# A change to a kernel

A Trainium2 kernel in raw Bass. Each change is traced through the code before it is run; then its result is given, and at the end why.

## The inputs

The reference program's inputs, by name, type and shape:

~~~text
L0_attn_x: float32 [1, 1024, 512]
L0_attn_wq_a: float32 [128, 512]
L0_attn_q_a_ln_w: float32 [128]
L0_attn_wq_b: float32 [4096, 128]
L0_attn_wkv_a: float32 [96, 512]
L0_attn_kv_a_ln_w: float32 [32]
L0_attn_wkv_b: float32 [6144, 32]
L0_attn_wo: float32 [512, 4096]
L0_ffn_gate_w: int32 [1376, 512]
L0_ffn_gate_s: float32 [1]
L0_ffn_up_w: int32 [1376, 512]
L0_ffn_up_s: float32 [1]
L0_ffn_down_w: int32 [512, 1376]
L0_ffn_down_s: float32 [1]
L0_c: float32 [1, 512]
L0_wmod: float32 [512, 3072]
~~~

## The kernel

This version passes the check below. Parts that the changes do not touch are left out, as marked.

~~~python
import concourse.bass as bass
from concourse import mybir
from concourse.alu_op_type import AluOpType as ALU
from contextlib import ExitStack
import math
import numpy as np
F32 = mybir.dt.float32
F32R = mybir.dt.float32r
BF16 = mybir.dt.bfloat16
I32 = mybir.dt.int32
ACT = mybir.ActivationFunctionType
AX = mybir.AxisListType
P = 128
S, D, H = 1024, 512, 32
R, L, HALF = 128, 32, 32
NOPE, VD = 64, 128
I = 1376
G, HG = 8, 4
KR = 2 * HALF + L
MASK_ROWS = P - KR - 1
KD = D // P
NS = S // P
QB = 512
# ... lines 24 to 28 left out
MASKED = -1e30
STEPS = [(qb, kt) for qb in range(NQB) for kt in range((qb + 1) * QB // P)]
NSTEP = len(STEPS)
ADDS = [s for s in range(NSTEP) if STEPS[s][1] > 0]
NADD = len(ADDS)
# ... lines 34 to 59 stand in the diff
def mask_rows():
# ... lines 61 to 72 stand in the diff
    m = 0.1 * math.log(128.0) + 1.0
    return (NOPE + 2 * HALF) ** -0.5 * m * m
def width(s):
    qb, kt = STEPS[s]
    return min(QB, (qb + 1) * QB - kt * P)
# ... lines 78 to 85 left out
DIAGONALS = [s for s in range(NSTEP) if first_tile(s) == STEPS[s][1]]
# ... lines 87 to 91 left out
    after = [s + 1 if s in held else s for s in range(NSTEP)]
# ... lines 93 to 100 left out
class Signals:
    def __init__(self, sem):
# ... lines 103 to 114 left out
        self.tr, self.hi, self.lo = sem("h_turned"), sem("h_high"), sem("h_low")
        self.pj, self.ss, self.rt, self.inv = sem("projected"), sem("squares"), sem("rms_roots"), sem("rms_inverse")
        self.rk, self.vr = sem("key_products"), sem("values_kept")
        self.cr, self.kr, self.t2 = sem("latents_read"), sem("key_made"), sem("latents_turned")
        self.qh, self.ql = sem("latents_high"), sem("latents_low")
# ... lines 120 to 134 stand in the diff
        self.mh, self.gt = sem("fold_high"), sem("gate_floor")
        self.ah, self.al, self.y, self.yr, self.yg = (
            sem("attn_high"), sem("attn_low"), sem("products"), sem("products_gated"), sem("residual"))
# ... lines 138 to 143 left out
        self.hh, self.hl = sem("hidden_high"), sem("hidden_low")
# ... lines 145 to 147 left out
class Memory:
    def __init__(self, nc):
        self.nc = nc
        self.at = 16512
        take = self.take
        self.ident = take("ident", [P, P])
# ... lines 154 to 167 left out
        self.Q = take("Q", [P, 2, 2, NQB, HG, QB], F32R)
# ... lines 169 to 171 left out
        rest = self.at
        self.KH = take("KH", [P, S], F32R)
        self.KL = take("KL", [P, S], F32R)
        self.V = take("V", [P, NS, L])
        late = self.at
# ... lines 177 to 180 left out
        big = self.at
        self.PR = take("PR", [P, 3, HG, QB])
        self.RD = take("RD", [P, QB])
# ... lines 184 to 191 stand in the diff
        self.WK = take("WK", [P, HG // 2, 2 * L])
        self.WF = take("WF", [P, 3 * P])
        self.WH = take("WH", [P, 3 * P], F32R)
# ... lines 195 to 211 stand in the diff
        self.WAL = take("WAL", [P, KD, ROWS], F32R)
        self.bias = take("bias", [P, ROWS], F32R)
# ... lines 214 to 216 left out
        self.lnkv = take("lnkv", [P, L])
        self.squares = take("squares", [P, 2, R + L])
        self.ms = take("ms", [P, 2, 2])
        self.rms = take("rms", [P, 2, 2])
        self.qn = take("qn", [P, 2, R])
# ... lines 222 to 227 stand in the diff
        self.hL = [low_early[:, st] for st in range(NS // 2)] + [low_late[:, st] for st in range(NS // 2)]
        self.at = queries + 4 * 2 * S * HG
        self.x = take("x_in", [P, NS, D])
        self.hH = take("hH", [P, NS, KD, P], F32R)
        assert self.at <= queries + 4 * 4 * S * HG
        self.at = late
        late_mod = [take(f"late_mod{n}", [P, KD, D]) for n in range(2)]
        assert self.at <= big
        self.at = loaded
        self.WVF = take("WV", [P, 2 * D])
        self.floor = take("floor", [P, 2, D])
        assert self.at <= folded_end
        self.at = late
        self.WI = take("WI", [P, 2, 2, KD, P], I32)
        self.DI = take("DI", [P, 2, D], I32)
        self.at = rotated
# ... lines 244 to 246 left out
        self.at = big
# ... lines 248 to 250 left out
        self.at = big
        self.DH = take("DH", [P, NCH, D], F32R)
        self.DL = take("DL", [P, NCH, D], F32R)
        self.at = rest
# ... lines 255 to 280 left out
    def take(self, name, shape, dt=F32):
        size = 2 if dt == BF16 else 4
        for n in shape[1:]:
            size *= n
        offset = self.at
        self.at += (size + 31) // 32 * 32
        assert self.at <= 229344, name
        return self.nc.alloc_sbuf_tensor_at(name, shape, dt, offset=offset)
    def hidden_part(self, hl, b):
        whole = self.Q[:, b, hl].rearrange("p f h q -> p (f h q)")
        lo = whole.shape[1] // 2 if b == 0 else 0
        return whole[:, lo:lo + NCH * P].rearrange("p (c n) -> p c n", n=P)
    def key_parts(self, b):
        return self.key[:, b].rearrange("p (n c) -> p c n", c=3)
    def slot(self, s):
        qb, kt = STEPS[s]
        return self.SUM[qb] if kt == 0 else self.PR[:, ADDS.index(s) % 2]
    def out_of(self, g, qb):
        return self.attn[:, g, qb * QB:(qb + 1) * QB]
QUERY_PLACES = [(0.10, ("w",), 0.8), (0.26, ("even", 0), 1.2),
                (0.29, ("odd", 0), 1.2), (0.34, ("lat", 0), 0.3), (0.36, ("low", 0), 0.9), (0.38, ("split", 0), 0.0),
# ... lines 302 to 319 stand in the diff
def window_table(w):
    places = []
    if w == G - 1:
        places += group_places(w, [(0.06 + 0.1 * m, ("fold", m), 1.3) for m in range(G)])
        places += group_places(w, [(0.3 + 0.3 * n, ("gate", n), 2.5) for n in range(2)])
        places += group_places(w, [(0.84 + 0.06 * st, ("high", st), 0.0) for st in range(2)])
        places += group_places(w, [(0.40 + 0.10 * d, ("mod", 2, d), 0.6) for d in range(KD)])
    else:
        places += group_places(w + 1, maxima_places(0.03, 0.76))
        if w < G - 2:
            places += group_places(w + 2, QUERY_PLACES)
# ... lines 331 to 333 left out
    places.sort(key=lambda x: x[0])
    table = []
    free = 0.0
    for n in range(NUNIT):
        place = (n + 1) / NUNIT
        for ago, s in SUMS[n]:
            if s in ADDS:
                free = max(free, place) + (HG * width(s) / 960 + 0.07) / WINDOW_US
        names = []
        while places and (n == NUNIT - 1 or max(places[0][0], free - SLACK) <= place):
            _, name, busy = places.pop(0)
            names.append(name)
            free = max(free, place) + busy / WINDOW_US
# ... lines 347 to 365 left out
FIRST_QUERIES = [[(kind, 0, hf) for kind in ("even", "odd", "lat", "low", "split")] for hf in range(2)]
FIRST_QUERIES[1].remove(("low", 0, 1))
FIRST_QUERIES[1].insert(3, ("w", 1))
MOD_STEPS = [("modstep", 0, n, k) for n in range(2) for k in range(KD)]
# ... lines 370 to 386 stand in the diff
RINGS = ((5, 6, 7), (3, 4, 5, 6, 7))
FIRST_BANK = 3
def side_turns():
    order = sum(INPUT_STEPS.values(), []) + FIRST_QUERIES[1] + FIRST_MAXIMA
# ... lines 391 to 393 left out
    order.append(("den", G - 1, 1))
    return {key: n for n, key in enumerate(key for key in order if key[0] in BANKED)}
TURN = side_turns()
DEN0 = {w: TURN[("den", w, 0)] for w in range(G)}
DEN1 = {w: TURN[("den", w, 1)] for w in range(G)}
def side_banks():
    last, banks = {}, []
    wide = {TURN[key] for key in FIRST_MAXIMA if key[0] in BANKED}
    for turn in range(len(TURN) + 2):
        bank = min(RINGS[turn in wide], key=lambda b: (last.get(b, -1), b))
        last[bank] = turn
# ... lines 405 to 407 left out
def bank_of(turn):
    return BANKS[turn]
# ... lines 410 to 415 left out
def freed(key):
    return uses(bank_of(TURN[key]), TURN[key]) + 1
def sp_program(nc, t, out, M, S_):
    sp = nc.sync
    def wait_free(engine, key):
        engine.wait_ge(S_.free[bank_of(TURN[key]) - FIRST_BANK], freed(key))
# ... lines 422 to 432 left out
    def send_queries(g, hf):
# ... lines 434 to 437 left out
        for h in range(HG):
            sp.dma_start(M.Q[0:KR, g % 2, :, hf, h, :].bitcast(F32),
                         M.TQ[h * L:(h + 1) * L, :, :, cols].bitcast(F32)).then_inc(S_.q[hf][h], 16)
    def send_first(hf, hl):
# ... lines 442 to 445 left out
        else:
            sp.wait_ge(S_.tl, hf + 1)
            wait_free(sp, ("lat", 0, hf))
        for h in range(HG):
            sp.dma_start(M.Q[0:KR, 0, hl, hf, h, :].bitcast(F32),
                         M.TQ[h * L:(h + 1) * L, :, hl, cols].bitcast(F32)).then_inc(
                             S_.q[hf][h] if hl == 0 else S_.qr[hf], 16)
    def send_maxima(g):
        wait_free(sp, ("rows", g))
# ... lines 455 to 470 stand in the diff
        sp.dma_start(M.WO[m % 2], t["wo"][m].rearrange("p (h d) -> p h d", h=HG)).then_inc(S_.wo[m % 2], 16)
    def load_gates(ch):
# ... lines 473 to 482 left out
    for st in range(NS):
        sp.dma_start(M.x[:, st, :], xt[:, st, :]).then_inc(S_.x[st], 16)
        if st == 0:
            load_columns(1)
            sp.dma_start(M.WA[:], t["wa"]).then_inc(S_.wa, 16)
            sp.dma_start(M.mask_raw[KR:P], t["mask_rows"]).then_inc(S_.mr, 16)
        if st == 2:
            sp.dma_start(M.rope_k[:], t["rope_k"]).then_inc(S_.rope, 16)
            for dst, name in ((M.lnkv, "lnkv"), (M.lnq, "lnq"), (M.ffn_s, "ffn_s")):
                sp.dma_start(dst[:], t[name]).then_inc(S_.small, 16)
# ... lines 493 to 498 left out
    send_mask_rows(0, M.KL[KR:P, :], S_.mk)
    send_mask_rows(1, M.KH[KR:P, :], S_.mk)
    for hl in range(2):
        send_mask_rows(2 + hl, M.Q[KR:P, 0, hl].rearrange("p f h q -> p (f h q)"), S_.mk)
    load_weights(1)
# ... lines 504 to 509 stand in the diff
        if w < G - 2:
            load_weights(w + 2)
# ... lines 512 to 521 stand in the diff
            for hf in range(2):
                for h in range(HG):
# ... lines 524 to 550 left out
    sp.wait_ge(S_.nd, 16 * G)
    sp.wait_ge(S_.st[0], 16 * NS // 2)
    sp.wait_ge(S_.st[1], 16 * (NS // 2 + 1))
def pe_program(nc, M, PS, S_):
    pe = nc.tensor
    def mod_rows(n, k):
        if k == 0:
            pe.wait_ge(S_.wm[4 + n], 16)
            pe.wait_ge(S_.scb, 1)
            pe.wait_ge(S_.lo, NS)
        ins = pe.matmul(PS[:, n, :], M.scb[:, k, :], M.mod_r[n][:, k, :], start=(k == 0), stop=(k == KD - 1))
        if k == KD - 1:
            ins.then_inc(S_.gp, 1)
    def shift_projected():
        pe.wait_ge(S_.wa, 16)
        pe.wait_ge(S_.tw, 1)
        for k in range(KD):
            ins = pe.matmul(PS[:, 5, 0:ROWS], M.twice[:, k, :], M.WA[:, k, :], start=(k == 0), stop=(k == KD - 1))
        ins.then_inc(S_.m, 1)
    def turn_inputs(st):
        b = st % 2
        pe.wait_ge(S_.xn, st + 1)
        if st >= 2:
            pe.wait_ge(S_.lo, st - 1)
        for d in range(KD):
            ins = pe.transpose(PS[:, b, d * P:(d + 1) * P], M.x[:, st, d * P:(d + 1) * P], M.ident[:])
        ins.then_inc(S_.tr, 1)
    def project_inputs(st):
# ... lines 579 to 583 left out
        if st == 0:
            pe.wait_ge(S_.lo, 1)
# ... lines 586 to 588 left out
        for n, (h, w) in enumerate(terms):
            if n == (2 if st == 0 else 1):
                pe.wait_ge(S_.wal, 1)
            if st > 0 and n == 2:
                pe.wait_ge(S_.lo, st + 1)
# ... lines 594 to 597 left out
        ins = pe.matmul(PS[:, 2 + b, 0:ROWS], M.oner[:], M.bias[:], start=False, stop=True)
        ins.then_inc(S_.pj, 1)
    def turn_latents(st):
# ... lines 601 to 607 left out
        pe.transpose(half[0:KR, P:2 * P], M.key[:, b, :], M.ident[:]).then_inc(S_.t2, 1)
    def side_bank(turn):
        bank = bank_of(turn)
        if uses(bank, turn) > 0:
            pe.wait_ge(S_.free[bank - FIRST_BANK], uses(bank, turn))
        return PS[:, bank, :]
    def fold_nope(g):
        bank = side_bank(TURN[("w", g)])
        pe.wait_ge(S_.w, 48 * (g + 1))
        for n in range(HG // 2):
            ins = pe.matmul(bank[:, 2 * n * L:2 * (n + 1) * L], M.WN[:, n, :], M.WK[:, n, :], start=True, stop=True)
        ins.then_inc(S_.side, 1)
    def project_queries(kind, g, hf):
        block = ("even", "odd", "lat").index(kind)
        cols = slice(hf * 512, hf * 512 + 512)
        bank = side_bank(TURN[(kind, g, hf)])
        pe.wait_ge(S_.wl, g + 1)
        if g == 0:
            pe.wait_ge(S_.ql, NS // 2 * (hf + 1))
        for k, (w, q) in enumerate(((M.WH, M.QNH), (M.WL, M.QNH), (M.WH, M.QNL))):
# ... lines 628 to 645 stand in the diff
        for h in range(HG):
            ins = pe.matmul(bank[h * L:(h + 1) * L, :], M.ones[:], M.SUM[qb][:, h, :], start=True, stop=True)
        ins.then_inc(S_.side, 1)
    def fold_values(m):
        bank = side_bank(TURN[("fold", G - 1, m)])
        pe.wait_ge(S_.wv, 16)
        pe.wait_ge(S_.wo[m % 2], 16 * (m // 2 + 1))
        for h in range(HG):
            ins = pe.matmul(bank[h * L:(h + 1) * L, :], M.WV[:, m, h, :], M.WO[m % 2][:, h, :], start=True, stop=True)
        ins.then_inc(S_.side, 1)
    def side(key):
        kind, g = key[0:2]
        if kind == "w":
            fold_nope(g)
        elif kind in ("even", "odd", "lat"):
# ... lines 661 to 674 left out
    def scores(w, s, i):
        qb, kt = STEPS[s]
        e = FIRST_EXP[s] + i // 2
        turn = NEXP * w + e
        if i % 2 == 0 and turn >= 2:
            pe.wait_ge(S_.p, turn - 1)
        ks = slice(kt * P, (kt + 1) * P)
        q0 = (first_tile(s) + i) * P - qb * QB
        qs = slice(q0, q0 + P)
        dst = PS[:, 2 * (turn % 2) + i % 2, :]
        diagonal = i == 0 and s in DIAGONALS
        if diagonal and s == 0:
# ... lines 687 to 693 stand in the diff
        if s == 0 and i == 0:
            pe.wait_ge(S_.nd, 16 * (w + 1))
        rows = P if diagonal else KR + 1
        ins = pe.matmul(dst, M.KH[0:rows, ks], M.Q[0:rows, w % 2, 1, qb, :, qs], start=False, stop=True)
        if i + 1 == EXPS[e][1] + EXPS[e][2]:
            ins.then_inc(S_.sc, 1)
    def values(w, s):
        qb, kt = STEPS[s]
        wd = width(s)
        pe.wait_ge(S_.p, NEXP * w + LAST_EXP[s] + 1)
        if kt == 0 and 2 * w + qb > 0:
            pe.wait_ge(S_.o, 2 * w + qb)
        for h in range(HG):
            ins = pe.matmul(PS[h * L:(h + 1) * L, 4, QB - wd:QB], M.V[:, kt, :], M.slot(s)[:, h, 0:wd],
                            start=(kt == 0), stop=(kt == blocks_of(qb) - 1))
        ins.then_inc(S_.pv, 1)
# ... lines 710 to 712 left out
    turn_inputs(1)
    for st in range(NS + 1):
# ... lines 715 to 721 stand in the diff
        if st > 0:
            turn_latents(st - 1)
        for key in INPUT_STEPS.get(st, ()):
            side(key)
    for key in FIRST_QUERIES[1]:
        side(key)
    pe.wait_ge(S_.cr, NS)
    for key in FIRST_MAXIMA:
        if key == ("part", 0, 0):
            keep_busy(2, 3)
        if key == ("rows", 0):
# ... lines 733 to 739 left out
    for bank in RINGS[1][:2]:
        pe.wait_ge(S_.free[bank - FIRST_BANK], uses(bank, len(TURN)))
# ... lines 742 to 751 left out
    def product_term(st, n):
# ... lines 753 to 760 left out
        for g in range(G):
            ins = pe.matmul(PS[:, out_bank(st), :], a[:, b, g, :], w[:, g, :], start=(n == 0 and g == 0),
                            stop=(n == 2 and g == G - 1))
        if n == 2:
            ins.then_inc(S_.y, 1)
    def turn_hidden(st):
# ... lines 767 to 770 left out
        for d in range(KD):
            ins = pe.transpose(PS[:, 1 + 2 * b, d * P:(d + 1) * P], M.xn2[:, b, d * P:(d + 1) * P], M.ident[:])
        ins.then_inc(S_.tr2, 1)
    for bank in RINGS[0]:
        pe.wait_ge(S_.free[bank - FIRST_BANK], uses(bank, len(TURN) - 1))
# ... lines 776 to 788 left out
    def gate_or_up(ch, hf, w):
        b, m = ch % 2, P if ch < NC else IT
        for n, (a, h) in enumerate(((M.FH, M.h2H), (M.FL, M.h2H), (M.FH, M.h2L))):
            for k in range(KD):
                ins = pe.matmul(PS[0:m, 4 * b + 2 * w + hf, :], a[b][:, w, k, 0:m],
# ... lines 794 to 797 left out
    def down(st):
# ... lines 799 to 801 left out
        for rest, chunks in ((0, range(NC)), (1, (NC,))):
# ... lines 803 to 806 left out
            for n, (a, w) in enumerate(((M.HH, M.DH), (M.HL, M.DH), (M.HH, M.DL))):
                for ch in chunks:
                    ins = pe.matmul(PS[:, 4 + b, :], a[b][0:k, ch, :], w[0:k, ch, :],
# ... lines 810 to 820 left out
    for bank in RINGS[0]:
# ... lines 822 to 838 left out
def act_program(nc, t, M, PS, S_):
# ... lines 840 to 848 left out
    def weights_modulated():
        act.wait_ge(S_.wa, 16)
        act.wait_ge(S_.mc, 1)
        for k in range(KD):
            ins = act.activation(M.WAH[:, k, :], M.WA[:, k, :], ACT.Copy, scale=M.mod_col[:, 0, k:k + 1])
        ins.then_inc(S_.wah, 1)
# ... lines 855 to 858 left out
    def h_high(st):
        act.wait_ge(S_.tr, st + 1)
        act.activation(M.hH[:, st].rearrange("p k n -> p (k n)"), PS[:, st % 2, :], ACT.Copy).then_inc(S_.hi, 1)
    def roots(st):
        b = st % 2
        bank = PS[:, 2 + b, :]
        act.wait_ge(S_.pj, st + 1)
# ... lines 866 to 873 left out
    def latents_high(st):
# ... lines 875 to 879 left out
        act.activation(M.KH[0:KR, cols], half[0:KR, P:2 * P], ACT.Copy).then_inc(S_.qh, 1)
    def weights_high(g):
        turn = TURN[("w", g)]
# ... lines 883 to 887 left out
        act.activation(M.WF[:, 0:2 * P], M.WP[:], ACT.Copy, scale=M.lnq[:]).then_inc(S_.wf, 1)
        act.wait_ge(S_.side, turn + 1)
        act.activation(M.WF[:, 2 * P:3 * P], PS[:, bank_of(turn), 0:P], ACT.Copy, scale=M.lnq[:]).then_inc(
            S_.free[bank_of(turn) - FIRST_BANK], 1)
        act.wait_ge(S_.wf, g + 1)
        act.wait_ge(S_.free[bank_of(TURN[("w", g)]) - FIRST_BANK], freed(("w", g)))
        act.activation(M.WH[:], M.WF[:], ACT.Copy).then_inc(S_.wh, 1)
    def queries_copied(kind, g, hf):
        turn = TURN[(kind, g, hf)]
        act.wait_ge(S_.side, turn + 1)
        act.wait_ge(S_.tl, 2 * g + hf - (1 if (g, hf) == (1, 0) else 0))
        act.activation(M.RT[:, ("even", "odd").index(kind), :], PS[:, bank_of(turn), :], ACT.Copy).then_inc(
            S_.free[bank_of(turn) - FIRST_BANK], 1)
    def latent_high(g, hf):
        turn = TURN[("lat", g, hf)]
        cols = slice(hf * 512, hf * 512 + 512)
        if g > 0:
            for h in range(HG):
                act.wait_ge(S_.q[hf][h], 16 * g)
        if g == 1:
# ... lines 908 to 932 stand in the diff
            for h in range(HG):
                act.wait_ge(S_.q[hf][h], 16 * g)
# ... lines 935 to 937 left out
        act.activation(M.TQ[:, 0:2, 0, cols], M.RE2 if (g, hf) == (0, 1) else M.RE, ACT.Copy).then_inc(S_.th, 1)
    def side(key):
        if key[0] == "w":
            weights_high(key[1])
        elif key[0] in ("even", "odd") and key[1] in HANDED:
            queries_copied(key[0], key[1], key[2])
        elif key[0] == "lat":
# ... lines 945 to 956 stand in the diff
        act.wait_ge(S_.no, 2 * (G - 1) + st * P // QB + 1)
        if st == 0:
            act.wait_ge(S_.side, TURN[("fold", G - 1, G - 1)] + 1)
        if st >= 2:
            act.wait_ge(S_.y, st - 1)
        act.activation(M.AH[:, st % 2], M.attn[:, :, st * P:(st + 1) * P], ACT.Copy).then_inc(S_.ah, 1)
    def exponentials(w, e):
        s, i, n = EXPS[e]
        qb, kt = STEPS[s]
        turn = NEXP * w + e
        act.wait_ge(S_.sc, turn + 1)
        if i == 0 and kt == 0:
            if w > 0:
                act.wait_ge(S_.side, (DEN0, DEN1)[qb][w - 1] + 1)
# ... lines 971 to 979 left out
    def empty(w, qb):
        act.wait_ge(S_.pv, NSTEP * w + (4 if qb == 0 else NSTEP))
        act.activation(M.out_of(w, qb), PS[:, 4, :], ACT.Copy).then_inc(S_.o, 1)
# ... lines 983 to 1003 left out
        for key in INPUT_STEPS.get(st, ()):
            side(key)
    for key in FIRST_QUERIES[1] + FIRST_MAXIMA:
# ... lines 1007 to 1022 left out
    def modulate2(st):
# ... lines 1024 to 1027 left out
        for d in range(KD):
            ins = act.activation(M.full2[:, b, d, :], PS[:, 1 + 2 * b, d * P:(d + 1) * P], ACT.Identity,
# ... lines 1030 to 1091 left out
def dve_program(nc, M, PS, S_):
# ... lines 1093 to 1108 left out
    def mod_first(n):
        dve.wait_ge(S_.silur, 1)
        dve.wait_ge(S_.wm[n], 16)
        for d in range(KD):
            ins = mod_column(n, d)
        ins.then_inc(S_.mc, 1)
    def shift_twice():
        dve.wait_ge(S_.mc, 2)
        dve.wait_ge(S_.one, 2)
        dve.tensor_copy(M.twice[:, :, 0:L + 1:L], M.mod_col[:, 1, :].unsqueeze(2).broadcast_to([P, KD, 2])).then_inc(S_.tw, 1)
# ... lines 1119 to 1121 left out
    def weights_rest():
        dve.wait_ge(S_.wah, 1)
        for k in range(KD):
            ins = dve.scalar_tensor_tensor(out=M.WAL[:, k, :], in0=M.WA[:, k, :], scalar=M.mod_col[:, 0, k:k + 1],
                                           in1=M.WAH[:, k, :].bitcast(F32), op0=ALU.mult, op1=ALU.subtract)
        ins.then_inc(S_.wal, 1)
    def shift_split():
# ... lines 1129 to 1131 left out
        low = M.bias[L:L + 1, :]
        dve.tensor_tensor(low, PS[L:L + 1, 5, 0:ROWS], low.bitcast(F32), ALU.subtract).then_inc(S_.bias, 1)
    def h_low(st):
        dve.wait_ge(S_.hi, st + 1)
        dve.tensor_tensor(M.hL[st].rearrange("p k n -> p (k n)"), PS[:, st % 2, :],
                          M.hH[:, st].rearrange("p k n -> p (k n)").bitcast(F32), ALU.subtract).then_inc(S_.lo, 1)
    def scale(st):
        b = st % 2
        bank = PS[:, 2 + b, :]
# ... lines 1141 to 1147 left out
        dve.tensor_tensor(M.rot[:, b, 1, :], bank[:, KV + L:ROWS], M.rope_k[:, st, 1, :], ALU.mult).then_inc(S_.rk, 1)
# ... lines 1149 to 1160 left out
    def even(g, hf):
        turn = TURN[("even", g, hf)]
        cols = slice(hf * 512, hf * 512 + 512)
        half = 2 * g + hf
        dve.wait_ge(S_.side, turn + 1)
# ... lines 1166 to 1169 left out
        dve.tensor_tensor(rt[:, 3, :], PS[:, bank_of(turn), :], M.sin[:, cols], ALU.mult).then_inc(S_.free[bank_of(turn) - FIRST_BANK], 1)
    def odd(g, hf):
        turn = TURN[("odd", g, hf)]
        cols = slice(hf * 512, hf * 512 + 512)
        dve.wait_ge(S_.side, turn + 1)
        rt = M.RT2 if (g, hf) == (0, 1) else M.RT
        dve.tensor_tensor(rt[:, 1, :], PS[:, bank_of(turn), :], M.sin[:, cols], ALU.mult)
        dve.tensor_tensor(rt[:, 2, :], PS[:, bank_of(turn), :], M.cos[:, cols], ALU.mult).then_inc(S_.free[bank_of(turn) - FIRST_BANK], 1)
        if (g, hf) == (0, 0):
            for kind in ("even", "odd"):
                dve.wait_ge(S_.free[bank_of(TURN[(kind, g, hf)]) - FIRST_BANK], freed((kind, g, hf)))
            dve.tensor_tensor(rt[:, 0, :], rt[:, 0, :], rt[:, 1, :], ALU.subtract).then_inc(S_.re, 1)
            dve.tensor_tensor(rt[:, 3, :], rt[:, 2, :], rt[:, 3, :], ALU.add).then_inc(S_.re, 1)
    def latent(g, hf):
        turn = TURN[("lat", g, hf)]
        cols = slice(hf * 512, hf * 512 + 512)
        dve.wait_ge(S_.lh, 2 * g + hf + 1)
# ... lines 1187 to 1211 stand in the diff
        if 2 * w + qb > 0:
            dve.wait_ge(S_.no, 2 * w + qb)
        dve.transpose(M.RD[:], PS[:, bank_of(turn), :]).then_inc(S_.free[bank_of(turn) - FIRST_BANK], 1)
    def invert(w, qb):
        half = 2 * w + qb
        dve.wait_ge(S_.free[bank_of((DEN0, DEN1)[qb][w]) - FIRST_BANK], freed(("den", w, qb)))
        dve.reciprocal(M.inverse[:], M.RD[:].rearrange("p (n l) -> p n l", l=L)[:, :, 0]).then_inc(S_.rd, 1)
        dve.wait_ge(S_.rd, 2 * half + 1)
        dve.transpose(M.RD[:].rearrange("p (n l) -> p n l", l=L),
                      M.inverse[:].unsqueeze(2).broadcast_to([P, QB // L, L])).then_inc(S_.rd, 1)
    def fold_copied(m):
        turn = TURN[("fold", G - 1, m)]
        dve.wait_ge(S_.side, turn + 1)
        if m == 0:
            dve.wait_ge(S_.sc, NEXP * (G - 1))
        dve.tensor_copy(M.MH[:, m, :], PS[:, bank_of(turn), :]).then_inc(S_.mh, 1)
        dve.wait_ge(S_.mh, m + 1)
        dve.tensor_tensor(M.ML[:, m, :], PS[:, bank_of(turn), :], M.MH[:, m, :].bitcast(F32),
                          ALU.subtract).then_inc(S_.free[bank_of(turn) - FIRST_BANK], 1)
    def floor_gate(n):
        gate = (M.gate_a, M.gate_b)[n]
        size, twice = M.floor[:, 0, :], M.floor[:, 1, :]
        dve.scalar_tensor_tensor(out=size, in0=gate[:], scalar=-1.0, in1=gate[:], op0=ALU.mult, op1=ALU.max).then_inc(S_.gt, 1)
        dve.tensor_scalar(twice, gate[:], 0.0, 2.0, ALU.is_ge, ALU.mult).then_inc(S_.gt, 1)
        dve.wait_ge(S_.gt, 4 * n + 2)
        dve.tensor_scalar(size, size, FLOOR, None, ALU.max).then_inc(S_.gt, 1)
        dve.wait_ge(S_.gt, 4 * n + 3)
        dve.scalar_tensor_tensor(out=gate[:], in0=twice, scalar=-1.0, in1=size, op0=ALU.add, op1=ALU.mult).then_inc(S_.gt, 1)
        dve.wait_ge(S_.gt, 4 * n + 4)
    def side(key):
        kind, g = key[0:2]
        if kind == "even" and g not in HANDED:
            even(g, key[2])
        elif kind == "odd" and g not in HANDED:
# ... lines 1246 to 1255 stand in the diff
            mod_late(key[2], key[3])
        elif kind == "den":
            sums_copied(g, key[2])
        elif kind == "inv":
            invert(g, key[2])
        elif kind == "fold":
            fold_copied(key[2])
        elif kind == "gate":
            floor_gate(key[2])
    def add(w, s):
        qb, kt = STEPS[s]
# ... lines 1267 to 1277 left out
    for k in range(KD):
        ins = dve.tensor_scalar(M.scb[:, k, :].rearrange("p (n l) -> p n l", l=L),
                                M.ones[:].unsqueeze(1).broadcast_to([P, P // L, L]), M.silu_c[:, k:k + 1], None, ALU.mult)
    ins.then_inc(S_.scb, 1)
# ... lines 1282 to 1314 left out
        for key in INPUT_STEPS.get(st, ()):
            side(key)
    for key in FIRST_QUERIES[1] + FIRST_MAXIMA:
# ... lines 1318 to 1393 left out
    def hidden_low(st, rest):
        b = st % 2
        dve.wait_ge(S_.hh, 2 * st + 1 + rest)
        if not rest:
            dve.tensor_tensor(M.HL[b][:, 0:NC, :], M.wide[:, :, st * P:(st + 1) * P], M.HH[b][:, 0:NC, :].bitcast(F32),
                              ALU.subtract).then_inc(S_.hl, 1)
        else:
            dve.tensor_tensor(M.HL[b][0:IT, NC, :], M.hid_rest[0:IT, st * P:(st + 1) * P],
                              M.HH[b][0:IT, NC, :].bitcast(F32), ALU.subtract).then_inc(S_.hl, 1)
# ... lines 1403 to 1430 left out
def pool_program(nc, M, S_):
    pool = nc.gpsimd
    pool.memset(M.ident[:], 0.0).then_inc(S_.const, 1)
# ... lines 1434 to 1437 left out
    pool.affine_select(out=M.ident[:], in_=M.ident[:], compare_op=ALU.not_equal, fill=1.0,
                       base=0, pattern=[[-1, P]], channel_multiplier=1).then_inc(S_.const, 1)
    pool.wait_ge(S_.const, 5)
    pool.memset(M.oner[:].bitcast(F32), 1.0).then_inc(S_.one, 1)
    pool.wait_ge(S_.one, 1)
# ... lines 1443 to 1454 stand in the diff
    def keys(st):
        b = st % 2
# ... lines 1457 to 1466 left out
    def rotate(g, hf):
        for kind in ("even", "odd"):
            pool.wait_ge(S_.free[bank_of(TURN[(kind, g, hf)]) - FIRST_BANK], freed((kind, g, hf)))
# ... lines 1470 to 1472 left out
    def rotate_even(g, hf):
        cols = slice(hf * 512, hf * 512 + 512)
        half = 2 * (g - 1) + hf
        pool.wait_ge(S_.free[bank_of(TURN[("even", g, hf)]) - FIRST_BANK], freed(("even", g, hf)))
# ... lines 1477 to 1479 left out
    def rotate_odd(g, hf):
        cols = slice(hf * 512, hf * 512 + 512)
        half = 2 * (g - 1) + hf
        pool.wait_ge(S_.free[bank_of(TURN[("odd", g, hf)]) - FIRST_BANK], freed(("odd", g, hf)))
        pool.tensor_tensor(M.RT[:, 2, :], M.RT[:, 1, :], M.cos[:, cols], ALU.mult).then_inc(S_.rp, 1)
        pool.wait_ge(S_.rp, 4 * half + 3)
        pool.tensor_tensor(M.RT[:, 1, :], M.RT[:, 1, :], M.sin[:, cols], ALU.mult).then_inc(S_.rp, 1)
    def rotated_sum(g, hf):
# ... lines 1488 to 1499 stand in the diff
            pool.wait_ge(S_.free[bank_of(TURN[("lat", g, hf)]) - FIRST_BANK], freed(("lat", g, hf)))
        pool.wait_ge(S_.th, 2 * g + hf + 1)
# ... lines 1502 to 1506 left out
        pool.tensor_tensor(M.out_of(w, qb), M.out_of(w, qb), M.RD[:], ALU.mult).then_inc(S_.no, 1)
    def side(key):
# ... lines 1509 to 1516 stand in the diff
            rotate_odd(g, key[2])
        elif kind == "sum":
            rotated_sum(g, key[2])
        elif kind == "odd" and (g, key[2]) != (0, 0):
            rotate(g, key[2])
        elif kind == "rest" or kind == "split" and (g, key[2]) != (0, 0):
            split_low(g, key[2])
        elif kind == "norm":
# ... lines 1525 to 1530 left out
        for key in INPUT_STEPS.get(st, ()):
            side(key)
    for key in FIRST_QUERIES[1] + FIRST_MAXIMA:
# ... lines 1534 to 1560 left out
def build(nc, t, out):
    with ExitStack() as top:
        S_ = Signals(lambda name: top.enter_context(nc.semaphore(name)))
        PS = top.enter_context(nc.psum_tensor("PS", [P, 8, 512], F32))
        M = Memory(nc)
# ... lines 1566 to 1571 left out
def rotary_tables():
    dim, base, factor, orig = 2 * HALF, 10000.0, 128.0, 1024
    def corr(r):
        return dim * math.log(orig / (r * 2 * math.pi)) / (2 * math.log(base))
    low, high = max(math.floor(corr(32.0)), 0), min(math.ceil(corr(1.0)), dim - 1)
    hi = high + 0.001 if low == high else float(high)
    ramp = np.clip((np.arange(dim // 2, dtype=np.float32) - low) / (hi - low), 0.0, 1.0)
    keep = 1.0 - ramp
# ... lines 1580 to 1632 left out
~~~

## The check

Each version is built for the chip and then run in the instruction-level simulator with its race detector on. The run must end, and the outputs must be finite and agree with the reference within bounds. A version can fail by a data race, a semaphore race, a deadlock, NaN or inf, wrong values, a read of memory that it has not written, or a refusal by the build. The simulator fills memory that was never written with NaN and refuses most reads of bytes that still belong to an earlier tile.

## Change 1, to the kernel above

~~~diff
--- before.py
+++ after.py
@@ -34,26 +34,12 @@
 ROWS = R + KR + 2 * HALF
 KV = R + 2 * HALF
 COLUMN_PARTS, ROW_PARTS = [1, 0, 4, 3], [2, 5]
-def maxima_parts():
-    earlier = []
-    for qt in (3, 2, 1, 4, 5, 6, 7):
-        for lo in range(0, qt * P, 512):
-            w = min(512, qt * P - lo)
-            n = 512 // w
-            earlier += [(qt, lo, w, h, n) for h in range(0, HG, n)]
-    parts = []
-    for k, part in enumerate(earlier):
-        parts.append(part)
-        qt = len(parts) - 1 - k
-        if qt < NS and k >= 2 + qt * (len(earlier) - 5) / NS:
-            parts.append((qt, qt * P, P, 0, HG))
-    return parts
-PARTS = maxima_parts()
+PARTS = [(qt, kt) for qt in range(NS) for kt in range(qt + 1)]
 HANDED = (1,)
 def is_diagonal(k):
-    return PARTS[k][1] == PARTS[k][0] * P
+    return PARTS[k][0] == PARTS[k][1]
 def mask_levels():
-    sizes = [2] * (MASK_ROWS * 2 - 3) + [3] * 3
+    sizes = [4] * (MASK_ROWS - 3) + [5] * 3
     starts = [sum(sizes[:n]) for n in range(len(sizes))]
     assert sum(sizes) == P - 1
     return list(zip(starts, sizes))
@@ -61,12 +47,17 @@
     k = np.zeros((2, L, P), np.float32)
     q = np.zeros((2, L, P), np.float32)
     for n, (start, size) in enumerate(mask_levels()):
-        hide, keep = (30, 45) if size == 2 else (20, 32)
-        row = (n // MASK_ROWS, 1 + n % MASK_ROWS)
+        hide, keep, near = (20, 32, 4) if size == 4 else (16, 23, 0)
+        row, at = 1 + n, 0
         for i in range(size):
-            q[row + (start + i,)] = -2.0 ** (hide - i * (hide + keep))
-            k[row + (start + 1 + i,)] = 2.0 ** (i * (hide + keep))
-        k[row + (slice(start + size + 1, P),)] = 2.0 ** ((size - 1) * (hide + keep))
+            if i > 0:
+                at += hide + (keep if i % 2 == 0 else near)
+            q[0, row, start + i] = -2.0 ** (hide - at)
+            if i % 2 == 0:
+                q[1, row, start + i] = -2.0 ** (hide - at)
+            else:
+                k[0, row, start + 1 + i:] = 2.0 ** at
+            k[1, row, start + 1 + i:] = 2.0 ** at
     k[1, 0] = 1.0
     return np.concatenate([k, q]).transpose(1, 0, 2)
 def softmax_scale():
@@ -120,15 +111,15 @@
         self.wf, self.wh, self.wl = sem("w_folded"), sem("w_high"), sem("w_low")
         self.side, self.free = sem("side_filled"), [sem(f"bank{b}_free") for b in RINGS[1]]
         self.rp = sem("rotary_products")
-        self.ds, self.dm = sem("diagonal_masked"), sem("diagonal_reduced")
         self.re, self.th, self.lh, self.tl = sem("rotated"), sem("rot_high"), sem("latent_high"), sem("rot_low")
         self.q = [[sem(f"q_half{hf}_sent{h}") for h in range(HG)] for hf in range(2)]
         self.qr = [sem("first_rests0_sent"), sem("first_rests1_sent")]
-        self.nj, self.nm, self.nd = sem("halves_joined"), sem("maxima_joined"), sem("maxima_sent")
+        self.nm, self.nd = sem("maxima_joined"), sem("maxima_sent")
         self.gp, self.gcp = sem("gate_products"), sem("gates_copied")
         self.mask = sem("more_constants")
         self.mr, self.mm, self.mk, self.mq = (
-            sem("mask_rows_loaded"), sem("mask_rows_made"), sem("mask_rows_even_sent"), sem("mask_rows_odd_sent"))
+            sem("mask_rows_loaded"), sem("mask_rows_made"), sem("mask_rows_even_sent"),
+            [sem("mask_rows_odd_high_sent"), sem("mask_rows_odd_low_sent")])
         self.sc, self.p, self.pv = sem("scores"), sem("weights"), sem("values")
         self.ad = sem("added")
         self.o, self.rd, self.no = sem("values_copied"), sem("sums_inverted"), sem("values_normal")
@@ -184,8 +175,7 @@
         self.inverse = take("inverse", [P, QB // L])
         rotated = self.at
         self.RT = take("RT", [P, 4, 512])
-        made = self.at
-        self.diag = take("diag", [P, 2, HG, P])
+        self.MX = take("MX", [P, NS, 2, HG, NS // 2, P // L])
         loaded = self.at
         self.WP = take("WP", [P, 2 * P])
         self.WN = take("WN", [P, HG // 2, R])
@@ -195,17 +185,10 @@
         self.WL = take("WL", [P, 3 * P], F32R)
         self.at = max(self.at, loaded + 4 * 4 * D)
         folded_end = self.at
-        self.NM = take("NM", [HG * NS, P], F32R)
+        self.NM = take("NM", [P, L], F32R)
         self.identb = take("identb", [P, P], BF16)
         self.c_rows = take("c_rows", [P, D])
-        self.NMa = take("NMa", [P, 2, HG, NS // 2])
-        self.NMb = take("NMb", [P, HG, NS // 2])
-        self.NMd = take("NMd", [P, 2, HG, NS // 2])
-        self.NMj = take("NMj", [P, 2, HG, NS // 2])
-        self.at = made
-        self.mask_raw = take("mask_raw", [P, 2 * 2, P])
-        self.mask_made = take("mask_made", [P, 2 * 2, P], F32R)
-        assert self.at <= loaded
+        self.NMj = take("NMj", [P, 2, HG, NS // 2, P // L])
         self.at = wide
         self.WA = take("WA", [P, KD, ROWS])
         self.WAH = take("WAH", [P, KD, ROWS], F32R)
@@ -222,6 +205,8 @@
         self.rot = take("rot", [P, 2, 2, 2 * HALF])
         self.key = take("key", [P, 2, KR])
         low_early = take("low_early", [P, NS // 2, KD, P], F32R)
+        self.mask_raw = take("mask_raw", [P, 2 * 2, P])
+        self.mask_made = take("mask_made", [P, 2 * 2, P], F32R)
         assert self.at <= rest
         self.at = big + 4 * 2 * HG * QB
         low_late = take("low_late", [P, NS // 2, KD, P], F32R)
@@ -302,18 +287,9 @@
                 (0.47, ("even", 1), 1.2), (0.50, ("odd", 1), 1.2), (0.55, ("lat", 1), 0.3), (0.57, ("low", 1), 0.9), (0.60, ("split", 1), 0.0)]
 WINDOW_US = 57.0
 SLACK = 0.04
-LEAST_BEHIND = 3
 def maxima_places(begin, end):
-    cost = [0.35 if is_diagonal(k) else 0.14 + PARTS[k][2] * PARTS[k][4] / 960 for k in range(len(PARTS))]
-    diagonals = [k for k in range(len(PARTS)) if is_diagonal(k)]
-    at = lambda k: begin + (end - begin) * sum(cost[:k]) / sum(cost)
-    places = []
-    for k in range(len(PARTS)):
-        for qt, d in enumerate(diagonals):
-            if k == min(d + LEAST_BEHIND + 1, (diagonals + [len(PARTS)] * 2)[qt + 2]):
-                places.append((at(k), ("least", qt), 0.65))
-        places.append((at(k), ("part", k), 0.0 if is_diagonal(k) else cost[k]))
-    return places + [(end + 0.02, ("join",), 0.1), (end + 0.12, ("rows",), 0.3)]
+    places = [(begin + (end - begin) * k / len(PARTS), ("part", k), 0.7) for k in range(len(PARTS))]
+    return places + [(end + 0.02, ("join",), 1.2), (end + 0.12, ("rows",), 0.3)]
 def group_places(g, places):
     return [(place, (name[0], g) + name[1:], 0.0 if name[0] in ("even", "odd") and g in HANDED else busy)
             for place, name, busy in places]
@@ -370,17 +346,15 @@
 INPUT_STEPS = {2: FIRST_FOLDS, NS - 3: FIRST_QUERIES[0][0:2], NS - 2: FIRST_QUERIES[0][2:5],
                NS - 1: [("rest", 0, 0)] + MOD_STEPS[0:1], NS: MOD_STEPS[1:2]}
 FIRST_MAXIMA = MOD_STEPS[2:3]
-MOD_PIECES = dict(zip((5, 10, 14, 18, 21), ([step] for step in MOD_STEPS[3:])))
-MOD_PIECES.update({7: [("modrow", 0, 0)], 26: [("modrow", 0, 1)]})
-LOW_PIECES = {0: [("low", 0, 1)], 14: [("low", 1, 0)], len(PARTS) - 1: [("lat", 1, 1)]}
-HANDED_PIECES = {0: [("even", 1, 0)], 1: [("odd", 1, 0)], 2: [("lat", 1, 0), ("sum", 1, 0)], 3: [("split", 1, 0)],
-                 5: [("even", 1, 1)], 6: [("odd", 1, 1)], 7: [("sum", 1, 1)]}
+MOD_PIECES = dict(zip((6, 12, 17, 21, 25), ([step] for step in MOD_STEPS[3:])))
+MOD_PIECES.update({8: [("modrow", 0, 0)], 30: [("modrow", 0, 1)]})
+LOW_PIECES = {0: [("low", 0, 1)], 16: [("low", 1, 0)], len(PARTS) - 1: [("lat", 1, 1)]}
+HANDED_PIECES = {3: [("even", 1, 0)], 7: [("odd", 1, 0)], 11: [("lat", 1, 0), ("sum", 1, 0)], 14: [("split", 1, 0)],
+                 22: [("even", 1, 1)], 26: [("odd", 1, 1)], 29: [("sum", 1, 1)]}
 for key in [key for _, key, _ in sorted(group_places(0, maxima_places(0.0, 0.9)), key=lambda x: x[0])]:
     FIRST_MAXIMA.append(key)
-    if key[0] == "part" and is_diagonal(key[2]):
-        FIRST_MAXIMA += HANDED_PIECES.get(PARTS[key[2]][0], [])
     if key[0] == "part":
-        FIRST_MAXIMA += MOD_PIECES.get(key[2], []) + LOW_PIECES.get(key[2], [])
+        FIRST_MAXIMA += HANDED_PIECES.get(key[2], []) + MOD_PIECES.get(key[2], []) + LOW_PIECES.get(key[2], [])
 FIRST_MAXIMA.insert(FIRST_MAXIMA.index(("join", 0)) + 1, ("low", 1, 1))
 FIRST_MAXIMA.append(("split", 1, 1))
 BANKED = ("w", "even", "odd", "lat", "part", "rows", "den", "fold")
@@ -455,16 +429,16 @@
         if g == 0:
             sp.wait_ge(S_.mk, 64)
         if g == 1:
-            sp.wait_ge(S_.mq, 32)
-        sp.dma_start(M.Q[KR:KR + 1, g % 2, 1].rearrange("p f h (n q) -> p (f h n) q", q=P).bitcast(F32),
+            sp.wait_ge(S_.mq[1], 16)
+        sp.dma_start(M.Q[KR:KR + 1, g % 2, 1].rearrange("p f h (n q) -> p (f h n) q", q=L).bitcast(F32),
                      M.NM[:].bitcast(F32)).then_inc(S_.nd, 16)
     def send_mask_rows(kind, dst, done):
         n = dst.shape[1] // P
         sp.dma_start(dst.rearrange("p (n q) -> p n q", q=P).bitcast(F32),
                      M.mask_made[KR:P, kind, :].bitcast(F32).unsqueeze(1).broadcast_to([P - KR, n, P])).then_inc(done, 16)
-    def copy_mask_rows(hl, done):
+    def copy_mask_rows(hl):
         sp.dma_start(M.Q[KR:P, 1, hl].rearrange("p f h q -> p (f h q)").bitcast(F32),
-                     M.Q[KR:P, 0, hl].rearrange("p f h q -> p (f h q)").bitcast(F32)).then_inc(done, 16)
+                     M.Q[KR:P, 0, hl].rearrange("p f h q -> p (f h q)").bitcast(F32)).then_inc(S_.mq[hl], 16)
     def load_wo(m):
         if m >= 2:
             sp.wait_ge(S_.side, TURN[("fold", G - 1, m - 2)] + 1)
@@ -504,6 +478,9 @@
     for hf in range(2):
         for hl in range(2):
             send_first(hf, hl)
+    sp.wait_ge(S_.pj, NS)
+    sp.wait_ge(S_.mk, 64)
+    copy_mask_rows(0)
     send_queries(1, 0)
     send_maxima(0)
     for w in range(G):
@@ -512,10 +489,8 @@
         if w < G - 1:
             send_queries(w + 1, 1)
         if w == 0:
-            sp.wait_ge(S_.pj, NS)
             sp.wait_ge(S_.nd, 16)
-            for hl in range(2):
-                copy_mask_rows(hl, S_.mq)
+            copy_mask_rows(1)
         if w < G - 2:
             send_queries(w + 2, 0)
         if w == G - 2:
@@ -628,18 +603,22 @@
             ins = pe.matmul(bank, w[:, block * P:(block + 1) * P], q[:, cols], start=(k == 0), stop=(k == 2))
         ins.then_inc(S_.side, 1)
     def maxima_part(g, k):
-        qt, lo, w, h0, n = PARTS[k]
+        qt, kt = PARTS[k]
+        f, rows = qt // 4, P if is_diagonal(k) else KR
         bank = side_bank(TURN[("part", g, k)])
-        qs = slice(qt % 4 * P, qt % 4 * P + P)
-        for i in range(n):
-            pe.wait_ge(S_.q[qt // 4][h0 + i], 16 * (g + 1))
-            ins = pe.matmul(bank[:, i * w:(i + 1) * w], M.Q[0:KR, g % 2, 0, qt // 4, h0 + i, qs],
-                            M.KH[0:KR, lo:lo + w], start=(i == 0), stop=(i == n - 1))
-        ins.then_inc(S_.side, 1)
+        if kt == 0 and qt % 4 == 0:
+            for h in range(HG):
+                pe.wait_ge(S_.q[f][h], 16 * (g + 1))
+        if k == 0 and g == 0:
+            pe.wait_ge(S_.mk, 64)
+        if k == 0 and g == 1:
+            pe.wait_ge(S_.mq[0], 16)
+        pe.matmul(bank, M.KH[0:rows, kt * P:(kt + 1) * P], M.Q[0:rows, g % 2, 0, f, :, qt % 4 * P:(qt % 4 + 1) * P],
+                  start=True, stop=True).then_inc(S_.side, 1)
     def maxima_rows(g):
         bank = side_bank(TURN[("rows", g)])
-        pe.wait_ge(S_.nm, g + 1)
-        pe.transpose(bank[0:HG * NS, 0:P], M.NMj[:].rearrange("p f h n -> p (f h n)"), M.ident[:]).then_inc(S_.side, 1)
+        pe.wait_ge(S_.nm, 2 * g + 2)
+        pe.transpose(bank[:, 0:P], M.NMj[:].rearrange("p f h n s -> p (f h n s)"), M.ident[:]).then_inc(S_.side, 1)
     def denominator(w, qb):
         bank = side_bank((DEN0, DEN1)[qb][w])
         pe.wait_ge(S_.ad, NADD * w + (3 if qb == 0 else NADD))
@@ -687,7 +666,8 @@
             if w == 0:
                 pe.wait_ge(S_.mk, 64)
             if w == 1:
-                pe.wait_ge(S_.mq, 32)
+                for hl in range(2):
+                    pe.wait_ge(S_.mq[hl], 16)
         pe.matmul(dst, M.KH[0:KR, ks], M.Q[0:KR, w % 2, 0, qb, :, qs], start=True, stop=False)
         rows = P if diagonal else KR
         pe.matmul(dst, M.KL[0:rows, ks], M.Q[0:rows, w % 2, 0, qb, :, qs], start=False, stop=False)
@@ -715,7 +695,7 @@
         if st < NS:
             project_inputs(st)
         if st == 0:
-            pe.wait_ge(S_.mask, 4)
+            pe.wait_ge(S_.mask, 3)
             keep_busy(7, 3)
         if st + 2 < NS:
             turn_inputs(st + 2)
@@ -908,25 +888,9 @@
             act.wait_ge(S_.qr[hf], 16 * HG)
         act.wait_ge(S_.side, turn + 1)
         act.activation(M.TQ[:, 2, 0, cols], PS[:, bank_of(turn), :], ACT.Copy).then_inc(S_.lh, 1)
-    def rows_copied(g):
-        turn = TURN[("rows", g)]
-        act.wait_ge(S_.side, turn + 1)
-        if g > 0:
-            act.wait_ge(S_.nd, 16 * g)
-        act.activation(M.NM[:], PS[0:HG * NS, bank_of(turn), 0:P], ACT.Copy).then_inc(S_.free[bank_of(turn) - FIRST_BANK], 1)
     def gate_copied(key):
         act.wait_ge(S_.gp, key[2] + 1)
         act.activation((M.gate_a, M.gate_b)[key[2]][:], PS[:, key[2], :], ACT.Copy).then_inc(S_.gcp, 1)
-    def diagonal_copied(g, k):
-        qt = PARTS[k][0]
-        turn = TURN[("part", g, k)]
-        if g == 0 and qt < 2:
-            act.wait_ge(S_.mk, 64)
-        if NS * g + qt >= 2:
-            act.wait_ge(S_.dm, NS * g + qt - 1)
-        act.wait_ge(S_.side, turn + 1)
-        act.activation(M.diag[:, qt % 2].rearrange("p h k -> p (h k)"), PS[:, bank_of(turn), :], ACT.Copy).then_inc(
-            S_.free[bank_of(turn) - FIRST_BANK], 1)
     def split_high(g, hf):
         cols = slice(hf * 512, hf * 512 + 512)
         if g > 0:
@@ -945,12 +909,8 @@
             latent_high(key[1], key[2])
         elif key[0] == "modrow":
             gate_copied(key)
-        elif key[0] == "rows":
-            rows_copied(key[1])
         elif key[0] == "split":
             split_high(key[1], key[2])
-        elif key[0] == "part" and is_diagonal(key[2]):
-            diagonal_copied(key[1], key[2])
         elif key[0] == "high":
             attn_high(key[2])
     def attn_high(st):
@@ -1187,25 +1147,30 @@
         dve.tensor_tensor(M.TQ[:, 2, 1, cols], PS[:, bank_of(turn), :], M.TQ[:, 2, 0, cols].bitcast(F32),
                           ALU.subtract).then_inc(S_.free[bank_of(turn) - FIRST_BANK], 1)
     def part_reduced(g, k):
-        qt, lo, w, h0, n = PARTS[k]
+        qt, kt = PARTS[k]
         turn = TURN[("part", g, k)]
-        dst = M.NMb[:, h0:h0 + n, qt % 4] if lo > 0 else M.NMa[:, qt // 4, h0:h0 + n, qt % 4]
+        if k == 0 and g == 0:
+            dve.wait_ge(S_.mask, 2)
         dve.wait_ge(S_.side, turn + 1)
-        dve.tensor_reduce(dst, PS[:, bank_of(turn), 0:n * w].rearrange("p (h k) -> p h k", k=w), axis=AX.X, op=ALU.max,
-                          negate=True).then_inc(S_.free[bank_of(turn) - FIRST_BANK], 1)
-    def diagonal_reduced(g, qt):
-        dve.wait_ge(S_.ds, NS * g + qt + 1)
-        dve.tensor_reduce(M.NMd[:, qt // 4, :, qt % 4], M.diag[:, qt % 2], axis=AX.X, op=ALU.max,
-                          negate=True).then_inc(S_.dm, 1)
+        dve.tensor_reduce(M.MX[:, kt, qt // 4, :, qt % 4, :],
+                          PS[:, bank_of(turn), :].rearrange("p (h s q) -> p h s q", h=HG, q=L), axis=AX.X, op=ALU.max,
+                          apply_transpose=True).then_inc(S_.free[bank_of(turn) - FIRST_BANK], 1)
     def join(g):
-        for k in (len(PARTS) - 3, len(PARTS) - 2, len(PARTS) - 1):
-            dve.wait_ge(S_.free[bank_of(TURN[("part", g, k)]) - FIRST_BANK], freed(("part", g, k)))
-        dve.tensor_tensor(M.NMa[:, 1], M.NMa[:, 1], M.NMb[:], ALU.min).then_inc(S_.nj, 1)
-        dve.wait_ge(S_.nj, g + 1)
-        dve.wait_ge(S_.dm, NS * (g + 1))
+        last = ("part", g, len(PARTS) - 1)
+        dve.wait_ge(S_.free[bank_of(TURN[last]) - FIRST_BANK], freed(last))
         if g > 0:
             dve.wait_ge(S_.side, TURN[("rows", g - 1)] + 1)
-        dve.tensor_tensor(M.NMj[:], M.NMa[:], M.NMd[:], ALU.min).then_inc(S_.nm, 1)
+        for f in range(2):
+            dve.tensor_reduce(M.NMj[:, f].rearrange("p h n s -> p (h n s)"),
+                              M.MX[:, 0:NS // 2 * (f + 1), f].rearrange("p k h n s -> p (h n s) k"), axis=AX.X,
+                              op=ALU.max).then_inc(S_.nm, 1)
+    def rows_reduced(g):
+        turn = TURN[("rows", g)]
+        dve.wait_ge(S_.side, turn + 1)
+        if g > 0:
+            dve.wait_ge(S_.nd, 16 * g)
+        dve.tensor_reduce(M.NM[:], PS[:, bank_of(turn), 0:P].rearrange("p (k q) -> p q k", q=L), axis=AX.X, op=ALU.max,
+                          negate=True).then_inc(S_.free[bank_of(turn) - FIRST_BANK], 1)
     def sums_copied(w, qb):
         turn = (DEN0, DEN1)[qb][w]
         dve.wait_ge(S_.side, turn + 1)
@@ -1246,10 +1211,10 @@
             odd(g, key[2])
         elif kind == "low":
             latent(g, key[2])
-        elif kind == "part" and not is_diagonal(key[2]):
+        elif kind == "part":
             part_reduced(g, key[2])
-        elif kind == "least":
-            diagonal_reduced(g, key[2])
+        elif kind == "rows":
+            rows_reduced(g)
         elif kind == "join":
             join(g)
         elif kind == "mod":
@@ -1443,12 +1408,11 @@
     pool.memset(M.twice[:], 0.0).then_inc(S_.one, 1)
     pool.wait_ge(S_.one, 2)
     pool.memset(M.identb[:], 0.0).then_inc(S_.mask, 1)
-    pool.memset(M.NMa[:], -MASKED).then_inc(S_.mask, 1)
-    pool.memset(M.NMb[:], -MASKED).then_inc(S_.mask, 1)
+    pool.memset(M.MX[:], MASKED).then_inc(S_.mask, 1)
     pool.wait_ge(S_.mask, 1)
     pool.affine_select(out=M.identb[:], in_=M.identb[:], compare_op=ALU.not_equal, fill=1.0, base=0,
                        pattern=[[-1, P]], channel_multiplier=1).then_inc(S_.mask, 1)
-    pool.wait_ge(S_.mask, 4)
+    pool.wait_ge(S_.mask, 3)
     pool.wait_ge(S_.mr, 16)
     pool.tensor_copy(M.mask_made[KR:P], M.mask_raw[KR:P]).then_inc(S_.mm, 1)
     pool.wait_ge(S_.mm, 1)
@@ -1488,12 +1452,6 @@
         pool.wait_ge(S_.rp, 4 * (2 * (g - 1) + hf) + 4)
         pool.tensor_tensor(M.RT[:, 0, :], M.RT[:, 0, :], M.RT[:, 1, :], ALU.subtract).then_inc(S_.re, 1)
         pool.tensor_tensor(M.RT[:, 3, :], M.RT[:, 2, :], M.RT[:, 3, :], ALU.add).then_inc(S_.re, 1)
-    def diagonal(g, k):
-        qt = PARTS[k][0]
-        tile = M.diag[:, qt % 2]
-        pool.wait_ge(S_.free[bank_of(TURN[("part", g, k)]) - FIRST_BANK], freed(("part", g, k)))
-        pool.affine_select(out=tile, in_=tile, compare_op=ALU.is_ge, fill=MASKED, base=0, pattern=[[0, HG], [-1, P]],
-                           channel_multiplier=1).then_inc(S_.ds, 1)
     def split_low(g, hf):
         cols = slice(hf * 512, hf * 512 + 512)
         if (g, hf) != (0, 1):
@@ -1509,8 +1467,6 @@
         kind, g = key[0:2]
         if kind == "w":
             weights_low(g)
-        elif kind == "part" and is_diagonal(key[2]):
-            diagonal(g, key[2])
         elif kind == "even" and g in HANDED:
             rotate_even(g, key[2])
         elif kind == "odd" and g in HANDED:
~~~

### Trace

1. Hunks in order.
 - `PARTS` becomes 36 tiles (qt, kt); `is_diagonal` and `mask_levels` change; `diagonal_masked`, `diagonal_reduced` and `halves_joined` go.
 - `mask_rows` gets a new factorisation into `k[0]`, `k[1]`, `q[0]`, `q[1]`.
 - Semaphores: `mq` becomes a pair, one per high/low part.
 - Memory: `diag` becomes `MX`; `NM` is [P, L]; `NMj` has a new shape; `mask_raw` and `mask_made` move behind `low_early`.
 - `maxima_places` is uniform; `MOD_PIECES`, `LOW_PIECES` and `HANDED_PIECES` are renumbered. This changes the order of side work and thus the turns in `TURN` and their banks.
 - SP: `send_maxima` row layout; `copy_mask_rows(0)` moved ahead of `send_queries(1, 0)`.
 - PE: `maxima_part`, `maxima_rows`, the `mq` waits, `mask` 3.
 - ACT: `rows_copied` and `diagonal_copied` removed.
 - DVE: `part_reduced` and `join` rewritten, `rows_reduced` added; `diagonal_reduced` removed.
 - Pool: `MX` memset, `diagonal` removed.

2. Mask numbers. MASK_ROWS = 128 - 96 - 1 = 31, so the sizes are 28*4 + 3*5 = 127 = P - 1, and `row` runs 1..31 within L = 32. Size 4 gives `at` = 0, 24, 76, 100. Query start+1 holds -2^-4 in `q[0]` and 0 in `q[1]`. In the scores, `k[0]`*`q[0]` + `k[1]`*`q[1]` gives 0 at key start+1 and -2^20 at start+2. Query start+2 leaves 2^-32 on its visible keys. Size 5 gives `at` = 0, 16, 55, 71, 110; the largest product is 2^(16+110) = 2^126, finite. The scores are masked properly.

3. Do the maxima suffer, since they use only KH and high Q, that is `k[1]`*`q[0]`? Query start+1 at key start+1 gets -2^-4 (size 4) or -1 (size 5). That moves the subtracted maximum slightly; numerator and denominator share it, so it cancels. Hidden keys still get at least 2^16 in magnitude.

4. Layout of the maxima. `maxima_part` puts keys on partitions and 4*128 = 512 columns in one bank. The reduction gives [P, 4, 4] into `MX[:, kt, qt // 4, :, qt % 4, :]`, which has shape [P, 4, 4]. `join` reduces over kt 0..3 or 0..7; tiles with kt > qt stay at the memset value -1e30. The transpose in `maxima_rows` makes rows (f h n s) and columns (k q). `rows_reduced` takes the maximum over 4 quadrants and negates. `send_maxima` views Q's row as 2*4*16 = 128 runs of 32, the same order. The Trainium skill does not say whether a reduction may carry `apply_transpose`; it does describe 32x32 DVE transposition, and nothing printed contradicts it.

5. Space. `MX` is 8*2*4*4*4*4 = 4096 bytes, equal to `diag`'s 2*4*128*4, so `loaded` does not move. `NM` shrinks from 512 to 128 bytes. The move of the mask buffers adds 4096 bytes before `assert self.at <= rest`; the lines fixing `wide` and `rest` are left out, so that total cannot be formed.

6. Does the early `copy_mask_rows(0)` overwrite live data? Q[:, 1, 0] is the 16384 bytes of `x_in` at `queries + 32768`. The wait `pj >= NS` stands before the copy, and the projections come after the transposes that read `x`. The source Q[KR:P, 0, 0] is covered by `mk >= 64` (four DMAs of 16). `copy_mask_rows(1)` still waits for `nd >= 16`, and `send_maxima(1)` waits for `mq[1] >= 16`. Ordered by the printed waits.

7. `MX` initialisation: Pool increments `mask` for `identb` (1), `MX` (2) and the affine select (3). DVE waits for 2 before its first reduction; PE waits for 3. The counts agree with the three increments.

8. Bank rotation with the new piece positions. The `FIRST_MAXIMA` turns are "wide" and use ring (3, 4, 5, 6, 7). The picker is `min(..., key=lambda b: (last.get(b, -1), b))`, least recently used, so after the first few wide turns bank(T + 5) = bank(T). Only kinds in `BANKED` take a turn; `modstep`, `modrow`, `low`, `sum` and `split` do not.

9. First trips: `lat(0, 1)` is in `FIRST_QUERIES[1]`, followed by `("w", 1)` and part 0, then `low(0, 1)`. That is two banked turns before its release. Can PE outrun the three-bank ring there? Part 0 takes bank 3 or 4 as never used, so no wait on the latent's bank arises.

10. Middle trip, g = 1, half 0. `HANDED_PIECES` puts `("lat", 1, 0)` after part 11, and `LOW_PIECES` puts `("low", 1, 0)` after part 16. Call lat's turn T. Parts 12, 13, 14, 15, 16 get T+1 .. T+5. By then 14 wide turns have gone (parts 0 to 11, `even(1, 0)`, `odd(1, 0)`), so the rotation is steady and part 16 receives the bank that holds `lat(1, 0)`.

11. Who frees that bank? ACT's `latent_high` ends with `.then_inc(S_.lh, 1)`, not `free`. The release is in DVE's `latent`: the subtract on `M.TQ[:, 2, 1, cols]` with `.then_inc(S_.free[bank_of(turn) - FIRST_BANK], 1)`, called by `kind == "low"`.

12. PE at part 16: `side_bank` executes `pe.wait_ge(S_.free[bank - FIRST_BANK], uses(bank, turn))`. The uses include lat's, so the semaphore is one short until `low(1, 0)`. DVE meets its keys in list order: `if key[0] == "part"` appends the `LOW_PIECES` entry after the part itself, so `part_reduced(0, 16)` comes before `latent(1, 0)`. `part_reduced` begins with `dve.wait_ge(S_.side, turn + 1)`, and that increment is on the very matmul PE has not issued. PE waits for DVE, DVE waits for PE.

13. Could another increment fill the missing count? Each turn frees its bank once, and no later turn of that bank can run before PE passes. Could the old placement show the turn arithmetic wrong? There the qt 2 diagonal came at list index 12, with lat after it, and `low(1, 0)` after part 14: only T+1 and T+2 lay between, inside five banks. The old order is consistent with this rule; the new distance of five parts brings the ring round to lat's bank. The loop bodies partly left out iterate over the same `FIRST_QUERIES[1] + FIRST_MAXIMA`, and the printed dispatch leads to these functions.

14. Remaining places. `even(1, *)` and `odd(1, *)` are freed by ACT's `queries_copied`, which waits only on earlier splits. `lat(1, 1)` after part 35 is followed by `join` and `low(1, 1)` with no banked turn between, so it is safe. Pool's `split_low(1, 0)` after part 14 waits for lat's bank to be freed, so it joins the stall as a victim rather than a cause.

15. Weighing. The mask arithmetic, the maxima layout and the moved copy hold on the printed lines; the unformed space sum and the reduction option stay open as build risks. The cycle at part 16 follows on every schedule from the bank rotation and the list order. Forecast: PE and DVE block for ever in the first maxima phase, a deadlock.

Verdict before the run: it deadlocks (chance of passing: 4 in 100).

### Result

The version deadlocked.

~~~text
DeadlockException: Deadlock detected!
simulate(): machine quiescent with 43 timeline(s) still parked — deadlock:
  core 0 I-1610: parked on SemWait { wait: SyncWait { sync_type: semaphore, id: 162, ant_name: Some("bank6_free"), wait_mode: sem_ge_imm, wait_value: Some(6), wait_reg: None }, receive_overhead_ns: 8 }
  core 0 I-187: parked on SemWait { wait: SyncWait { sync_type: semaphore, id: 168, ant_name: Some("rot_low"), wait_mode: sem_ge_imm, wait_value: Some(3), wait_reg: None }, receive_overhead_ns: 0 }
  core 0 I-2088: parked on SemWait { wait: SyncWait { sync_type: semaphore, id: 158, ant_name: Some("side_filled"), wait_mode: sem_ge_imm, wait_value: Some(28), wait_reg: None }, receive_overhead_ns: 7 }
[cut]
~~~

## Trying a fix

Step 12 found this. I-2088, `side_filled` >= 28, fits `part_reduced(0, 16)`, turn 27; I-1610, `bank6_free` >= 6, fits Pool's wait in `split_low(1, 0)`, for the same count as PE's wait before part 16, with `lat(1, 0)`, turn 22, unreleased. I-187 (`rot_low` >= 3) is likely a victim. `("low", 1, 0)` must precede part 16.

~~~diff
--- before.py
+++ after.py
@@ -349,5 +349,5 @@
 MOD_PIECES = dict(zip((6, 12, 17, 21, 25), ([step] for step in MOD_STEPS[3:])))
 MOD_PIECES.update({8: [("modrow", 0, 0)], 30: [("modrow", 0, 1)]})
-LOW_PIECES = {0: [("low", 0, 1)], 16: [("low", 1, 0)], len(PARTS) - 1: [("lat", 1, 1)]}
+LOW_PIECES = {0: [("low", 0, 1)], 14: [("low", 1, 0)], len(PARTS) - 1: [("lat", 1, 1)]}
 HANDED_PIECES = {3: [("even", 1, 0)], 7: [("odd", 1, 0)], 11: [("lat", 1, 0), ("sum", 1, 0)], 14: [("split", 1, 0)],
                  22: [("even", 1, 1)], 26: [("odd", 1, 1)], 29: [("sum", 1, 1)]}
~~~

With `low(1, 0)` after part 14, DVE frees bank 6 two parts before PE asks for it again. ACT's `latent_high(1, 0)` stands earlier, so `lh` is reachable, and no bank turn or space total moves, since `low` takes no turn. Pool then raises `rot_low` to 3, and SP gets it. The remaining risk is a fault hidden behind the stall: the transposed reduction, the mask values or left-out window lines. Chance of passing: 84 in 100.

The patched version passed the check.

The pass confirms that the stall at part 16 was the fault and that no second one failed this check; it does not prove the change on a chip, where the patched version was not run. The patch cures the fault: the release comes earlier and no wait is added. It gives up only the later slot of `low(1, 0)`. Turns 22 and 27 and bank 6 rest on the left-out `FIRST_FOLDS`, which the try does not say.

## Why change 1 failed

The rule is that the engine that releases a bank must reach the release without first waiting for a matmul that PE issues only after it has taken the bank again. Here DVE waits on every part, so the release must stand, in the list that PE and DVE both follow, before the part that takes the bank again. It comes from `side_bank`, which waits for all earlier uses to be freed, and from `part_reduced`, which cannot finish before its own matmul. For the latent that release is the subtract in `latent`, called for `low`.

The first kernel had lat after part 12 and `low` after 14, so the ring did not come round between them. The code's waits would hang a chip too (not run); the Trainium skill's page "Debugging Trainium Hangs" lists unsatisfiable waits as a cause.

The trace in hindsight. The forecast was right, by the real cause. Steps 10 to 12 decided it, and the patched version's pass bears them out.

Step 2 is false in "leaves 2^-32": `k[0]`*`q[0]` and `k[1]`*`q[1]` each give -2^-32 at key start+2, so the sum there is -2^-31, still negligible. Step 14 is false in "waits only on earlier splits": `queries_copied` also has `act.wait_ge(S_.side, turn + 1)`.

Step 6 rested on the left-out definition of `queries`. The patched version's pass settles step 5's space sum and step 4's `apply_transpose` for this build and simulator.

To carry over. When side work is re-placed in a list that rotates PSUM banks, count the banked turns from each key to the entry that releases its bank; here, with five banks, one list for PE and DVE, and a fifth later turn that is a part on which DVE itself waits, the release must come before that turn.
